# A change to a kernel

A Trainium2 kernel in raw Bass for eight cores. Each change is traced through the code before it is run; then its result is given, and at the end why.

## The inputs

From the reference program:

~~~python
kernel_name = 'mk_hybrid_d1_jaxref_r8_c9af60'
~~~

The reference program's inputs, by name, type and shape, before any split over the cores:

~~~text
L0_attn_a_hidden_states: float32 [8, 256, 128]
L0_attn_a_in_proj_w: float32 [512, 128]
L0_attn_a_conv_w: float32 [256, 1, 4]
L0_attn_a_conv_b: float32 [256]
L0_attn_a_A_log: float32 [4]
L0_attn_a_dt_w: float32 [4, 256]
L0_attn_a_dt_b: float32 [4]
L0_attn_a_B_w: float32 [256, 256]
L0_attn_a_C_w: float32 [256, 256]
L0_attn_a_D: float32 [4]
L0_attn_a_ln_w: float32 [256]
L0_attn_a_ln_b: float32 [256]
L0_attn_a_out_proj_w: float32 [128, 256]
L0_attn_b_W_DQ: float32 [64, 8]
L0_attn_b_W_UQ: float32 [8, 64]
L0_attn_b_W_DKV: float32 [128, 8]
L0_attn_b_W_UKV: float32 [16, 128]
L0_attn_b_W_QR: float32 [64, 8]
L0_attn_b_W_KR: float32 [64, 8]
L0_attn_b_W_O: float32 [8, 8]
L0_attn_b_q_norm_w: float32 [8]
L0_attn_b_k_norm_w: float32 [8]
L0_ffn_shared_w1: float32 [512, 128]
L0_ffn_shared_w2: float32 [128, 512]
L0_ffn_experts_w1: float32 [8, 512, 128]
L0_ffn_experts_w2: float32 [8, 128, 512]
L0_ffn_gate_w: float32 [8, 128]
~~~

## The kernel

This version passes the check below. Parts that the changes do not touch are left out, as marked.

~~~python
from contextlib import ExitStack
import numpy as np
import concourse.bass as bass
from concourse import mybir
F32 = mybir.dt.float32
F32R = mybir.dt.float32r
BF16 = mybir.dt.bfloat16
U32 = mybir.dt.uint32
I32 = mybir.dt.int32
ALU = mybir.AluOpType
ACT = mybir.ActivationFunctionType
AX = mybir.AxisListType
CORES = 8
P = 128
LN_EPS = 1e-5
RMS_EPS = 1.1920929e-07
MASKED = -1e30
def hybrid_kernel(nc, x, front_w, mamba_w, moe_w, latent_w, low_w, w_o_t, out):
    C, D = x.shape[1], x.shape[2]
    T = C * P
    KI, NH, TAPS = 2, 4, 4
    DI = KI * P
    HP = DI // NH
# ... lines 24 to 27 left out
    H = 16
    HD = D // H
    HG = 4
    NG = H // HG
# ... lines 32 to 37 stand in the diff
    RING = 4
    assert C == 2 and D == P and HALF == T and NE == 8
    with ExitStack() as ctx:
        def sb(name, shape, dt=F32, stack=ctx):
            return stack.enter_context(nc.sbuf_tensor(name, shape, dt))
        def sem(name):
            return ctx.enter_context(nc.semaphore(name))
        PS = ctx.enter_context(nc.psum_tensor("PS", [P, 8, 512], F32))
        X = sb("X", [P, C, D])
        ident = sb("ident", [P, 2 * P])
        ln_st = sb("ln_st", [P, C, 6])
        ln_mv = sb("ln_mv", [P, C, 2])
# ... lines 50 to 57 stand in the diff
        head_of = sb("head_of", [P, H])
        head_in = sb("head_in", [P, 2 * HG])
        w_hi = sb("w_hi", [P, 1 + NE, 2, HID], F32R)
        w_lo = sb("w_lo", [P, 1 + NE, 2, HID], F32R)
# ... lines 62 to 82 left out
        small = sb("small", [HD, NSEC * HD])
        av = sb("av", [HD, HD])
        rep8 = sb("rep8", [HD, H, HD])
        wa_rep = sb("wa_rep", [P, NSEC * HD])
        w_all = sb("w_all", [P, NSEC + 1, HG, HD])
# ... lines 88 to 115 left out
        v_half, v, nabs, vp, q, u, lg, DT_s, la, AB = (sb(f"dt_{n}", [P, C, NH], stack=mamba)
                                                       for n in ("half", "v", "nabs", "vp", "q", "u", "lg", "DT", "la", "AB"))
# ... lines 118 to 124 left out
        dec = sb("dec", [P, NH, DEC], stack=mamba)
        mix = sb("mix", [P, NH, DEC], stack=mamba)
# ... lines 127 to 133 left out
        attn = ExitStack()
        xa_t = sb("xa_t", [P, T], stack=attn)
        sq = sb("sq", [P, TILES, 2 * HG * HD], stack=attn)
        ss = sb("ss", [P, TILES, 2, HG], stack=attn)
        k1 = sb("k1", [P, TILES, HG, HD], stack=attn)
        k2 = sb("k2", [P, TILES, HG, HD], stack=attn)
        q1 = sb("q1", [P, TILES, HG, HD], stack=attn)
        q_pad = sb("q_pad", [P, TILES, HG, SLOT], stack=attn)
# ... lines 142 to 150 stand in the diff
        o_r = sb("o_r", [P, 2, C, H // 2, HD], stack=attn)
        attn.close()
        s_x = sem("s_x"); s_front = sem("s_front"); s_mw = sem("s_mw"); s_aw = sem("s_aw"); s_out = sem("s_out")
        s_raw = [sem(f"s_raw{k}") for k in range(1 + NE)]
        s_hi_a = sem("s_hi_a"); s_w_lo = sem("s_w_lo")
        s_const = sem("s_const"); s_ident = sem("s_ident"); s_rep = sem("s_rep"); s_head_in = sem("s_head_in")
        s_mv = sem("s_mv"); s_ln_lg = sem("s_ln_lg"); s_rs = sem("s_rs"); s_xn = sem("s_xn")
        s_stats = sem("s_stats"); s_x1 = sem("s_x1"); s_xb = sem("s_xb")
        s_zero = sem("s_zero"); s_xn_ps = sem("s_xn_ps"); s_xnt_a = sem("s_xnt_a"); s_xnt_d = sem("s_xnt_d")
        s_xc_ps = sem("s_xc_ps"); s_z_ps = sem("s_z_ps");
        s_tap_row = sem("s_tap_row"); s_w_tap = sem("s_w_tap"); s_tap = sem("s_tap")
        s_z = sem("s_z"); s_zt_ps = sem("s_zt_ps"); s_zt = sem("s_zt"); s_wo = sem("s_wo");
        s_skip = sem("s_skip"); s_v_ps = sem("s_v_ps")
        s_turn_w = sem("s_turn_w"); s_xs = sem("s_xs"); s_ea = sem("s_ea")
        s_nabs = sem("s_nabs"); s_u = sem("s_u"); s_lg = sem("s_lg")
        s_la = sem("s_la"); s_ab = sem("s_ab"); s_b_ps = sem("s_b_ps"); s_c_ps = sem("s_c_ps")
        s_bt = sem("s_bt"); s_ct = sem("s_ct"); s_xdt = sem("s_xdt")
        s_ab_ps = sem("s_ab_ps"); s_dec = sem("s_dec"); s_g_ps = sem("s_g_ps"); s_mix = sem("s_mix")
        s_y_ps = sem("s_y_ps"); s_yst = sem("s_yst"); s_ymv = sem("s_ymv"); s_ylg = sem("s_ylg"); s_yrs = sem("s_yrs")
        s_ob_ps = sem("s_ob_ps"); s_gated = sem("s_gated"); s_gt_ps = sem("s_gt_ps"); s_gt = sem("s_gt"); s_gt_d = sem("s_gt_d"); s_o_ps = sem("s_o_ps")
        s_ss = sem("s_ss"); s_sslg = sem("s_sslg"); s_rr = sem("s_rr")
        def pair(name):
            return [sem(f"{name}{m}") for m in range(2)]
        m_xt_ps = sem("m_xt_ps"); m_xh = pair("m_xh"); m_xl = sem("m_xl"); m_xt = pair("m_xt")
        m_lg_ps = sem("m_lg_ps"); m_lg = pair("m_lg"); m_gap = pair("m_gap"); m_th = pair("m_th")
        m_gates = pair("m_gates"); m_gates_ps = sem("m_gates_ps"); m_gates_t = pair("m_gates_t")
        m_gates_d = pair("m_gates_d"); m_gb = [pair(f"m_gb{i}_") for i in range(2)]
        m_up = pair("m_up"); m_hi = pair("m_hi"); m_lo = pair("m_lo"); m_down = pair("m_down")
        m_gated = pair("m_gated"); m_acc = pair("m_acc"); m_acc_ps = pair("m_acc_ps"); m_res = pair("m_res")
        s_aw_ps = sem("s_aw_ps"); s_small = sem("s_small"); s_qrow = sem("s_qrow"); s_small2 = sem("s_small2")
        s_wrep = sem("s_wrep"); s_wall = sem("s_wall"); s_rowk = sem("s_rowk"); s_pads = sem("s_pads")
# ... lines 182 to 202 stand in the diff
            return PS[:, n % RING, cols] if n < UNITS - 1 else h_last[:, cols]
        DOWN_BANKS = (4, 6, 7, 5)
        def down_bank(e):
            return DOWN_BANKS[e % len(DOWN_BANKS)]
# ... lines 207 to 217 left out
        def projected(bank, n):
            return PS[:, bank:bank + n, :].rearrange("p i (c n) -> p (i c) n", c=C)[:, :, 0:(NSEC + 1) * HG * HD]
# ... lines 220 to 226 left out
        def wide(t, b, n):
            return part(t, b).rearrange("p t j e -> p (t j) e").unsqueeze(2).broadcast_to((P, TILES // 2 * HG, n, HD))
        @block.sync
        def _(sp):
            sp.dma_start(X[0:P // 2, :, :], x[0:P // 2]).then_inc(s_x, 16)
# ... lines 232 to 254 left out
            for m in range(2):
# ... lines 256 to 258 left out
                for i, (e0, e1) in enumerate(((0, 2), (2, NE))):
# ... lines 260 to 263 left out
            sp.dma_start(out[:, 0, :], X[:, 0, :]).then_inc(s_out, 16)
            sp.wait_ge(s_out, 16 * C)
        @block.gpsimd
        def _(pool):
            def take_low(k, part):
                pool.wait_ge(s_hi_a, 2 * k + part + 1)
                pool.tensor_tensor(w_lo[:, k, part, :], raw[:, k, part, :], w_hi[:, k, part, :].bitcast(F32),
                                   ALU.subtract).then_inc(s_w_lo, 1)
            def constants():
                pool.memset(ident[:, :], 0.0).then_inc(s_const, 1)
                pool.wait_ge(s_const, 1)
                pool.affine_select(out=ident[:, 0:P], in_=ident[:, 0:P], compare_op=ALU.not_equal, fill=1.0,
                                   base=0, pattern=[[-1, P]], channel_multiplier=1).then_inc(s_ident, 1)
                pool.memset(head_of[:, :], 1.0).then_inc(s_const, 1)
                pool.wait_ge(s_ident, 1)
                pool.tensor_copy(rep8[:, :, :], ident[0:HD, 0:HD].unsqueeze(1).broadcast_to((HD, H, HD))).then_inc(s_rep, 1)
                pool.wait_ge(s_const, 2)
                pool.affine_select(out=head_of[:, :], in_=head_of[:, :], compare_op=ALU.is_ge, fill=0.0,
                                   base=0, pattern=[[-HD, H]], channel_multiplier=1).then_inc(s_const, 1)
                pool.wait_ge(s_const, 3)
                pool.affine_select(out=head_of[:, :], in_=head_of[:, :], compare_op=ALU.is_ge, fill=0.0,
                                   base=HD - 1, pattern=[[HD, H]], channel_multiplier=-1).then_inc(s_const, 1)
                pool.wait_ge(s_const, 4)
                pool.tensor_tensor(head_in[:, :], head_of[:, 0:2 * HG], head_of[:, 2 * HG:H], ALU.add).then_inc(s_head_in, 1)
                pool.wait_ge(s_head_in, 1)
                pool.tensor_tensor(head_in[:, 0:HG], head_in[:, 0:HG], head_in[:, HG:2 * HG], ALU.add).then_inc(s_head_in, 1)
            def masks():
                pool.iota(iota_i[:, :], pattern=[[1, NE]], base=0, channel_multiplier=0).then_inc(s_const, 1)
# ... lines 292 to 301 stand in the diff
                for k in range(KI):
                    pool.tensor_scalar(skip_d[:, k, :], ident[:, 0:P], skip_s[:, k:k + 1], None, ALU.mult).then_inc(s_skip, 1)
            def turning_weights():
# ... lines 305 to 309 left out
            def output_weights():
                pool.wait_ge(s_mw, 16)
                pool.tensor_copy(turn_w[:, :, 2 * HEAD - NH:2 * HEAD], dt_w_s).then_inc(s_turn_w, 1)
                for t, by in ((wo_b, ln_bs_s), (wo_w, ln_ws_s)):
                    for k in range(KI):
                        pool.tensor_scalar(t[:, k, :], w_out_s[:, k, :], by[:, k:k + 1], None, ALU.mult).then_inc(s_wo, 1)
            def attention_weights():
                pool.wait_ge(s_wrep, 1)
                pool.wait_ge(s_head_in, 2)
                pool.tensor_tensor(w_all[:, 0:NSEC, :, :], wa_rep[:, :].rearrange("p (s e) -> p s e", s=NSEC).unsqueeze(2)
                                   .broadcast_to((P, NSEC, HG, HD)),
                                   head_in[:, 0:HG].unsqueeze(1).unsqueeze(3).broadcast_to((P, NSEC, HG, HD)),
                                   ALU.mult).then_inc(s_wall, 1)
                pool.wait_ge(s_wall, 1)
                pool.wait_ge(s_rowk, 1)
                pool.tensor_tensor(w_all[:, NSEC, :, :], w_all[:, 1, :, :], row_k[:, :, :], ALU.mult).then_inc(s_wall, 1)
# ... lines 326 to 335 stand in the diff
                pool.wait_ge(s_khi, b + 1)
                pool.tensor_tensor(slots(k_pad, b, 2, 1).bitcast(F32R), wide(k2, b, 1), slots(k_pad, b, 0, 1),
                                   ALU.subtract).then_inc(s_klo, 1)
            def query_low(b):
# ... lines 340 to 355 stand in the diff
            mamba_weights()
            masks()
            output_weights()
            for k in range(1 + NE):
                for part in range(2):
                    take_low(k, part)
# ... lines 362 to 380 stand in the diff
                act.preload_act_table_set("natural_log_exp_and_others")
            def ln_root(n):
                for c in range(C):
# ... lines 384 to 386 left out
                    act.activation(ln_rs(n, c), ln_lg[:, c:c + 1], ACT.Exp, scale=-0.5).then_inc(s_rs, 1)
            def round_high(k, part):
                act.wait_ge(s_raw[k], 16)
                act.copy(w_hi[:, k, part, :], raw[:, k, part, :]).then_inc(s_hi_a, 1)
            def mamba_act():
                act.dma_start(X[P // 2:P, :, :], x[P // 2:P]).then_inc(s_x, 16)
# ... lines 393 to 396 left out
                act.copy(xn_t[:, TAPS - 1:TAPS - 1 + P], PS[:, 0, 0:P]).then_inc(s_xnt_a, 1)
# ... lines 398 to 407 left out
                act.activation(u[:, :, :], nabs[:, :, :], ACT.Exp).then_inc(s_u, 1)
# ... lines 409 to 411 left out
                act.activation(ea[:, :], a_log_s, ACT.Exp).then_inc(s_ea, 1)
                act.wait_ge(s_la, 1)
                act.activation(AB[:, :, :], la[:, :, :], ACT.Exp, scale=-1.0).then_inc(s_ab, 1)
# ... lines 415 to 443 left out
            def moe_act(m):
# ... lines 445 to 455 left out
                if m == 0:
                    act.wait_ge(s_aw_ps, 3)
                    act.copy(wa_rep[:, :], PS[:, 2, 0:NSEC * HD]).then_inc(s_wrep, 1)
                act.wait_ge(m_xl, m + 1)
                act.copy(xt[:, :].rearrange("p (c t) -> p c t", c=C), turned).then_inc(m_xt[m], 1)
# ... lines 461 to 468 left out
            def attn_act():
# ... lines 470 to 472 left out
                act.copy(xa_t[:, rows(0)], turned[:, 0, :]).then_inc(s_xat, 1)
# ... lines 474 to 480 left out
                def root(b):
                    act.wait_ge(s_sslg, b + 1)
                    act.activation(part(ss, b), part(ss, b), ACT.Exp, scale=-0.5).then_inc(s_rr, 1)
                def key_high(b):
                    act.wait_ge(s_k2, b + 1)
                    act.copy(slots(k_pad, b, 0, 2).bitcast(F32R), wide(k2, b, 2)).then_inc(s_khi, 1)
                def query_high(b):
                    act.wait_ge(s_q1, b + 1)
                    act.copy(slots(q_pad, b, 0, 3)[:, :, 0:3:2, :].bitcast(F32R), wide(q1, b, 2)).then_inc(s_qhi, 1)
                def value_columns(b):
# ... lines 491 to 514 stand in the diff
                value_columns(0)
                root(1)
# ... lines 517 to 552 stand in the diff
            moe_act(1)
            act.wait_ge(m_res[1], C)
            act.dma_start(out[:, 1, :], X[:, 1, :]).then_inc(s_out, 16)
        @block.tensor
        def _(pe):
            eye = ident[:, 0:P]
            def keep_clock(n, bank):
                for _ in range(n):
                    pe.matmul(PS[:, bank, :], still[:, 0:P], still[:, :], start=True, stop=True)
            def mamba_pe():
# ... lines 563 to 595 left out
                def turned_decays(half):
                    for h in (2 * half, 2 * half + 1):
                        for c in range(C):
                            at_ = (h % 2) * T + c * P
# ... lines 600 to 615 left out
                lanes = [slice(HP * i, HP * (i + 1)) for i in range(2)]
# ... lines 617 to 692 left out
            def moe_pe(m):
# ... lines 694 to 735 left out
                def logits_of_rows():
                    pe.wait_ge(m_xt[m], 1)
                    for c in range(C):
                        mm = pe.matmul(PS[:, 7, c * NE:(c + 1) * NE], xt[:, rows(c)], gate_w_s, start=True, stop=True)
# ... lines 740 to 768 left out
                for c in range(C):
                    pe.matmul(PS[:, 6 + c, 0:P], acc[:, rows(c)], eye, start=True, stop=False)
                for c in range(C):
# ... lines 772 to 778 stand in the diff
                    pe.transpose(turned[:, c, :], xn[:, c, :], eye).then_inc(s_xa_ps, 1)
                pe.wait_ge(s_wall, 2)
                for half in range(2):
# ... lines 782 to 790 stand in the diff
                    for c in range(C):
# ... lines 792 to 934 stand in the diff
                keep_clock(12, 6)
            mamba_pe()
            moe_pe(0)
# ... lines 938 to 940 left out
        def _(dve):
            def tile_stats(n, c):
                dve.bn_stats(ln_st[:, c, :], X[:, c, :]).then_inc(s_stats, 1)
                dve.wait_ge(s_stats, C * n + c + 1)
                dve.bn_aggr(ln_mv[:, c, :], ln_st[:, c, :]).then_inc(s_mv, 1)
            def normalise(n):
                for c in range(C):
                    dve.wait_ge(s_rs, C * n + c + 1)
                    dve.scalar_tensor_tensor(xn[:, c, :], X[:, c, :], ln_mv[:, c, 0:1], ln_rs(n, c).broadcast_to((P, D)),
                                             ALU.subtract, ALU.mult).then_inc(s_xn, 1)
            def convolution():
                dve.wait_ge(s_xc_ps, 1)
                dve.tensor_scalar(conv_o[:, :], PS[:, 3, 0:T], conv_w_s[:, 1, TAPS - 1:TAPS], conv_b_s[:, 1:2],
                                  ALU.mult, ALU.add).then_inc(s_tap, 1)
                for delay in range(1, TAPS):
                    dve.wait_ge(s_tap, delay)
                    dve.scalar_tensor_tensor(conv_o[:, delay:T], PS[:, 3, 0:T - delay],
                                             conv_w_s[:, 1, TAPS - 1 - delay:TAPS - delay], conv_o[:, delay:T],
                                             ALU.mult, ALU.add).then_inc(s_tap, 1)
            def step_sizes():
# ... lines 961 to 965 left out
                dve.scalar_tensor_tensor(nabs[:, :, :], v[:, :, :], -1.0, v[:, :, :], ALU.mult, ALU.min).then_inc(s_nabs, 1)
# ... lines 967 to 1064 left out
            def moe_dve(m):
# ... lines 1066 to 1145 left out
                for c in range(C):
                    dve.tensor_tensor(gy[:, NE % 2, rows(c)], gates_b[:, NE - 1, rows(c)], PS[:, down_bank(NE), rows(c)],
                                      ALU.mult).then_inc(m_gated[m], 1)
                for c in range(C):
                    dve.wait_ge(m_acc_ps[m], c + 1)
                    dve.tensor_tensor(X[:, c, :], X[:, c, :], PS[:, 6 + c, 0:P], ALU.add).then_inc(m_res[m], 1)
# ... lines 1152 to 1155 left out
            def attn_dve():
                normalise(2)
                dve.wait_ge(s_xa_ps, 2)
                dve.tensor_copy(xa_t[:, rows(1)], turned[:, 1, :]).then_inc(s_xat_d, 1)
                def mean_squares(b):
                    dve.wait_ge(s_sq, b + 1)
                    dve.tensor_reduce(part(ss, b).rearrange("p t s j -> p (t s j)"),
                                      sq[:, 4 * b:4 * b + 4, :].rearrange("p t (n e) -> p (t n) e", e=HD),
                                      AX.X, ALU.add).then_inc(s_ss, 1)
                def roots(b, s):
                    return part(ss, b)[:, :, s, :].unsqueeze(3).broadcast_to((P, TILES // 2, HG, HD))
                def keys(b):
                    dve.wait_ge(s_rr, b + 1)
                    dve.tensor_tensor(part(k1, b), section(b, NSEC), roots(b, 1), ALU.mult)
                    dve.tensor_tensor(part(q1, b), section(b, 0), roots(b, 0), ALU.mult).then_inc(s_q1, 1)
                def rotated(b):
                    dve.drain()
                    dve.tensor_tensor(part(k2, b), part(k1, b), section(b, 3), ALU.add).then_inc(s_k2, 1)
                def key_low(b):
# ... lines 1175 to 1212 stand in the diff
                    dve.wait_ge(s_or, half + 1)
                    dve.reciprocal(den[:, half], row_values(half)[:, :, :, HD]).then_inc(s_div, 1)
                def divided(half):
                    dve.wait_ge(s_div, 2 * half + 1)
                    dve.tensor_tensor(o_r[:, half], row_values(half)[:, :, :, 0:HD],
                                      den[:, half].unsqueeze(3).broadcast_to((P, C, H // 2, HD)), ALU.mult).then_inc(s_div, 1)
                def added(half):
                    dve.wait_ge(s_div, 2 * half + 2)
                    own = X[:, :, half * H // 2 * HD:(half + 1) * H // 2 * HD]
                    dve.tensor_tensor(own, own, o_r[:, half].rearrange("p c h e -> p c (h e)"), ALU.add).then_inc(s_ox, 1)
# ... lines 1223 to 1271 left out
~~~

## The check

Each version is built for the chip and then run in the instruction-level simulator with its race detector on. The run must end, and the outputs must be finite and agree with the reference within bounds. A version can fail by a data race, a semaphore race, a deadlock, NaN or inf, wrong values, a read of memory that it has not written, or a refusal by the build. The simulator fills memory that was never written with NaN and refuses most reads of bytes that still belong to an earlier tile.

## Change 1, to the kernel above

~~~diff
--- before.py
+++ after.py
@@ -32,6 +32,7 @@
     TILES = NG * C
     NSEC = 4
     SLOT = 32
+    BLOCKS = 3
     DEC = T + P
     N_LN = 4
     UNITS = 2 * (1 + NE)
@@ -50,8 +51,8 @@
         ln_lg = sb("ln_lg", [P, C])
         xn = sb("xn", [P, C, D])
         ident_b = sb("ident_b", [P, P], BF16)
-        mask_ts = sb("mask_ts", [P, 4, P], BF16)
-        mask_st = sb("mask_st", [P, 4, P], BF16)
+        mask_ts = sb("mask_ts", [P, BLOCKS, P], BF16)
+        mask_st = sb("mask_st", [P, C, P], BF16)
         still = sb("still", [P, 512], BF16)
         iota = sb("iota", [P, NE])
         iota_i = sb("iota_i", [P, NE], I32)
@@ -142,9 +143,8 @@
         k_pad = sb("k_pad", [P, TILES, HG, SLOT], stack=attn)
         v_pad = sb("v_pad", [P, TILES, HG, SLOT], stack=attn)
         q_t = sb("q_t", [P, 2, NG, T], F32R, stack=attn)
-        k_z = sb("k_z", [P, NG, HG, T], F32R, stack=attn)
-        k_t = sb("k_t", [P, NG, T], stack=attn)
-        neg_max = sb("neg_max", [P, NG, C, HG], stack=attn)
+        k_t = sb("k_t", [P, NG, T], F32R, stack=attn)
+        neg_max = sb("neg_max", [P, NG, HG, C], stack=attn)
         probs = sb("probs", [P, 3, HG, DEC], stack=attn)
         o_t = sb("o_t", [P, NG, T], stack=attn)
         den = sb("den", [P, 2, C, H // 2], stack=attn)
@@ -182,21 +182,26 @@
         s_xa_ps = sem("s_xa_ps"); s_xat = sem("s_xat"); s_xat_d = sem("s_xat_d"); s_qkvm_ps = sem("s_qkvm_ps"); s_sq = sem("s_sq")
         s_v = sem("s_v"); s_k2 = sem("s_k2"); s_q1 = sem("s_q1"); s_qhi = sem("s_qhi")
         s_qlo = sem("s_qlo"); s_khi = sem("s_khi"); s_klo = sem("s_klo"); s_kt_ps = sem("s_kt_ps"); s_qt_ps = sem("s_qt_ps")
-        s_qt = sem("s_qt"); s_kz_a = sem("s_kz_a"); s_klo_d = sem("s_klo_d"); s_kz_d = sem("s_kz_d"); s_kt1 = sem("s_kt1"); s_kt = sem("s_kt"); s_kz_p = sem("s_kz_p")
+        s_qt = sem("s_qt"); s_klo_d = sem("s_klo_d"); s_kt = sem("s_kt")
         s_seen = sem("s_seen"); s_m_ps = sem("s_m_ps"); s_max = sem("s_max")
-        s_nm = sem("s_nm"); s_q2_ps = sem("s_q2_ps"); s_q2 = sem("s_q2"); s_e_ps = sem("s_e_ps"); s_exp = sem("s_exp")
+        s_nm = sem("s_nm"); s_q2_ps = sem("s_q2_ps"); s_q2 = sem("s_q2"); s_q2_d = sem("s_q2_d"); s_e_ps = sem("s_e_ps"); s_exp = sem("s_exp")
         s_pv = sem("s_pv"); s_ot = sem("s_ot"); s_ot_d = sem("s_ot_d");
         s_ox = sem("s_ox"); s_or = sem("s_or"); s_div = sem("s_div")
         block = ctx.enter_context(nc.Block())
         EARLY = 4
         def rows(c):
             return slice(c * P, (c + 1) * P)
-        def m_banks(g):
-            return (0, 6) if g == 0 else (4, 2)
-        def e_banks(g):
-            return (0, 6) if g < NG - 1 else (4, 2)
-        def o_bank(g):
-            return 7 if g < NG - 1 else 3
+        M_BANKS = ((0, 1), (6, 7))
+        E_UNITS = (((0, 1), (3, 4)), ((2,), (5,)), ((3,), (3,)),
+                   ((0, 1), (4, 5)), ((2,), (3,)), ((3,), (4,)),
+                   ((2,), (5,)), ((3,), (3,)), ((0, 1), (4, 5)),
+                   ((2,), (3,)), ((0, 1), (4, 5)), ((3,), (3,)))
+        NU = len(E_UNITS) // NG
+        O_BANKS = (0, 1, 6, 7)
+        def strip(j):
+            return slice(SLOT * j, SLOT * (j + 1))
+        def causal(blocks):
+            return blocks.rearrange("p (k t) -> p k t", k=BLOCKS)[:, 0:BLOCKS:2, :]
         def chunks(n):
             return [slice(0, 2 * T)] if n < UNITS - 1 else [slice(0, T), slice(T, 2 * T)]
         def whole(n, cols):
@@ -292,10 +297,10 @@
                 pool.wait_ge(s_const, 5)
                 pool.wait_ge(s_zero, 3)
                 pool.tensor_copy(iota[:, :], iota_i[:, :]).then_inc(s_const, 1)
-                pool.affine_select(out=mask_ts[:, :, :], in_=mask_ts[:, :, :], compare_op=ALU.is_ge, fill=MASKED,
-                                   base=0, pattern=[[0, 4], [-1, P]], channel_multiplier=1).then_inc(s_const, 1)
+                pool.affine_select(out=mask_ts[:, 0:BLOCKS:2, :], in_=mask_ts[:, 0:BLOCKS:2, :], compare_op=ALU.is_ge, fill=MASKED,
+                                   base=0, pattern=[[0, C], [-1, P]], channel_multiplier=1).then_inc(s_const, 1)
                 pool.affine_select(out=mask_st[:, :, :], in_=mask_st[:, :, :], compare_op=ALU.is_ge, fill=MASKED,
-                                   base=0, pattern=[[0, 4], [1, P]], channel_multiplier=-1).then_inc(s_const, 1)
+                                   base=0, pattern=[[0, C], [1, P]], channel_multiplier=-1).then_inc(s_const, 1)
                 pool.tensor_copy(ident_b[:, :], ident[:, 0:P]).then_inc(s_const, 1)
             def mamba_weights():
                 pool.wait_ge(s_front, 2 * 16)
@@ -326,10 +331,9 @@
             def attention_pads():
                 pool.wait_ge(m_xt_ps, C)
                 pool.wait_ge(s_w_lo, 2 * (1 + NE))
-                pool.memset(k_z[:, :, :, :].bitcast(F32), 0.0).then_inc(s_pads, 1)
                 for pad in (q_pad, k_pad, v_pad):
                     pool.memset(pad[:, :, :, :], 0.0).then_inc(s_pads, 1)
-                pool.wait_ge(s_pads, 4)
+                pool.wait_ge(s_pads, 3)
                 pool.memset(k_pad[:, :, :, 3 * HD:3 * HD + 2], 1.0).then_inc(s_pads, 1)
                 pool.memset(v_pad[:, :, :, HD:HD + 1], 1.0).then_inc(s_pads, 1)
             def key_low(b):
@@ -340,16 +344,19 @@
                 pool.wait_ge(s_qhi, b + 1)
                 pool.tensor_tensor(slots(q_pad, b, 1, 1).bitcast(F32R), wide(q1, b, 1), slots(q_pad, b, 0, 1),
                                    ALU.subtract).then_inc(s_qlo, 1)
-            def keys_apart(g, heads_):
+            def maxima_apart(g):
+                maxima = neg_max[:, g, :, :].rearrange("p j c -> p c j")
+                nm_hi, nm_lo = (q_pad[:, C * g:C * (g + 1), :, 3 * HD + a] for a in range(2))
+                pool.wait_ge(s_max, 4 * (g + 1))
+                pool.tensor_copy(nm_hi.bitcast(F32R), maxima).then_inc(s_nm, 1)
+                pool.wait_ge(s_nm, 2 * g + 1)
+                pool.tensor_tensor(nm_lo.bitcast(F32R), maxima, nm_hi, ALU.subtract).then_inc(s_nm, 1)
+            def hide_future(u):
+                g, heads_ = u // NU, E_UNITS[u][0]
+                pool.wait_ge(s_exp, u + 1)
                 for j in heads_:
-                    lanes = slice(SLOT * j, SLOT * (j + 1))
-                    pool.tensor_copy(k_z[lanes, g, j, :], k_t[lanes, g, :]).then_inc(s_kz_p, 1)
-            def hide_future(g):
-                pairs = [[0, HG], [1, P]]
-                for c, at_ in enumerate((0, T)):
-                    pool.wait_ge(s_exp, 2 * g + c + 1)
-                    pool.affine_select(out=probs[:, g % 3, :, at_:at_ + P], in_=probs[:, g % 3, :, at_:at_ + P],
-                                       compare_op=ALU.is_ge, fill=0.0, base=0, pattern=pairs,
+                    seen = causal(probs[:, g % 3, j, :])
+                    pool.affine_select(out=seen, in_=seen, compare_op=ALU.is_ge, fill=0.0, base=0, pattern=[[0, C], [1, P]],
                                        channel_multiplier=-1).then_inc(s_seen, 1)
             constants()
             turning_weights()
@@ -362,19 +369,21 @@
                 if k == NE - 1:
                     attention_weights()
             attention_pads()
-            pool.wait_ge(s_pads, 6)
+            pool.wait_ge(s_pads, 5)
             query_low(0)
             key_low(1)
             query_low(1)
             pool.wait_ge(s_qlo, 2)
-            pool.wait_ge(s_kt1, 1)
-            keys_apart(1, (2, 3))
-            pool.wait_ge(s_kt, 1)
-            keys_apart(2, (2, 3))
-            keys_apart(3, range(HG))
-            pool.wait_ge(s_kz_p, 8)
-            for g in range(NG - 1):
-                hide_future(g)
+            maxima_apart(0)
+            maxima_apart(1)
+            hide_future(0)
+            hide_future(1)
+            maxima_apart(2)
+            hide_future(2)
+            hide_future(3)
+            maxima_apart(3)
+            for u in range(4, NU * (NG - 1)):
+                hide_future(u)
         @block.scalar
         def _(act):
             def both_logs():
@@ -491,24 +500,25 @@
                     act.wait_ge(s_k2, b + 1)
                     act.copy(part(v_pad, b)[:, :, :, 0:HD], section(b, 2)).then_inc(s_v, 1)
                 def turned_keys(g):
-                    act.wait_ge(s_kt_ps, 1)
-                    for j in range(HG // 2):
-                        lanes = slice(SLOT * j, SLOT * (j + 1))
-                        act.copy(k_z[lanes, g, j, :], PS[lanes, 4, g * T:(g + 1) * T]).then_inc(s_kz_a, 1)
+                    act.wait_ge(s_kt_ps, g + 1)
+                    act.copy(k_t[:, g, :], PS[:, (4, 7)[g], 0:T]).then_inc(s_kt, 1)
                 def turned_queries(g):
-                    act.wait_ge(s_qt_ps, 1)
-                    act.copy(q_t[:, 0, g, :], PS[:, 7, g * T:(g + 1) * T]).then_inc(s_qt, 1)
+                    act.wait_ge(s_qt_ps, g + 1)
+                    act.copy(q_t[:, 0, g, :], PS[:, (5, 6)[g], 0:T]).then_inc(s_qt, 1)
                 def queries_out(g):
                     act.wait_ge(s_q2_ps, g + 1)
-                    act.copy(q_t[:, 1, g, :], PS[:, 3, 0:T]).then_inc(s_q2, 1)
-                def values_out(g):
-                    act.wait_ge(s_pv, g + 1)
-                    act.copy(o_t[:, g, :], PS[:, o_bank(g), 0:T]).then_inc(s_ot, 1)
+                    act.copy(q_t[:, 1, g, :], PS[:, 2, 0:T]).then_inc(s_q2, 1)
+                def weights(u):
+                    g, (heads_, banks) = u // NU, E_UNITS[u]
+                    act.wait_ge(s_e_ps, u + 1)
+                    act.activation(probs[:, g % 3, heads_[0]:heads_[-1] + 1, :],
+                                   PS[:, banks[0]:banks[-1] + 1, 0:DEC],
+                                   ACT.Exp).then_inc(s_exp, 1)
                 squares(0)
                 log(0)
                 root(0)
                 squares(1)
-                act.wait_ge(s_pads, 6)
+                act.wait_ge(s_pads, 5)
                 key_high(0)
                 query_high(0)
                 log(1)
@@ -517,36 +527,25 @@
                 turned_keys(0)
                 turned_queries(0)
                 turned_keys(1)
+                turned_queries(1)
                 key_high(1)
                 query_high(1)
                 value_columns(1)
-                act.wait_ge(s_kz_d, 2)
-                act.copy(k_t[P // 2:P, 1, :], PS[P // 2:P, 4, T:2 * T]).then_inc(s_kt1, 1)
-                turned_queries(1)
-                act.wait_ge(s_kt_ps, 2)
+                act.wait_ge(s_kt_ps, 3)
                 act.copy(k_t[:, 2:NG, :], PS[:, 5, :].rearrange("p (g t) -> p g t", g=2)).then_inc(s_kt, 1)
-                act.wait_ge(s_qt_ps, 2)
-                act.copy(q_t[:, 0, 2:NG, :], PS[:, 3, :].rearrange("p (g t) -> p g t", g=2)).then_inc(s_qt, 1)
-                act.wait_ge(s_kt, 1)
-                for j in range(HG // 2):
-                    lanes = slice(SLOT * j, SLOT * (j + 1))
-                    act.copy(k_z[lanes, 2, j, :], k_t[lanes, 2, :]).then_inc(s_kz_a, 1)
+                act.wait_ge(s_qt_ps, 3)
+                act.copy(q_t[:, 0, 2:NG, :], PS[:, 4, :].rearrange("p (g t) -> p g t", g=2)).then_inc(s_qt, 1)
                 queries_out(0)
                 for g in range(NG):
-                    if g >= 2:
-                        values_out(g - 2)
-                    wide_, narrow = e_banks(g)
                     if g >= 3:
                         act.wait_ge(s_pv, g - 2)
-                    act.wait_ge(s_e_ps, 2 * g + 1)
-                    act.activation(probs[:, g % 3, :, 0:T], PS[:, wide_:wide_ + 2, :].rearrange("p k (j t) -> p (k j) t", j=2),
-                                   ACT.Exp).then_inc(s_exp, 1)
+                    weights(NU * g)
+                    weights(NU * g + 1)
                     if g + 1 < NG - 1:
                         queries_out(g + 1)
-                    act.wait_ge(s_e_ps, 2 * g + 2)
-                    act.activation(probs[:, g % 3, :, T:DEC], PS[:, narrow, :].rearrange("p (j t) -> p j t", j=HG),
-                                   ACT.Exp).then_inc(s_exp, 1)
-                values_out(NG - 1)
+                    weights(NU * g + 2)
+                act.wait_ge(s_pv, NG)
+                act.copy(o_t[:, NG - 1, :], PS[:, O_BANKS[NG - 1], 0:T]).then_inc(s_ot, 1)
             mamba_act()
             moe_act(0)
             attn_act()
@@ -772,7 +771,6 @@
                     pe.wait_ge(m_gated[m], NE + c + 1)
                     pe.matmul(PS[:, 6 + c, 0:P], gy[:, NE % 2, rows(c)], eye, start=False, stop=True).then_inc(m_acc_ps[m], 1)
             def attn_pe():
-                halves = [slice(P // 2 * i, P // 2 * (i + 1)) for i in range(2)]
                 keep_clock(8, 0)
                 for c in range(C):
                     pe.wait_ge(s_xn, C * 2 + c + 1)
@@ -782,9 +780,8 @@
                     for c in range(C):
                         pe.wait_ge((s_xat, s_xat_d)[c], 1)
                         for i in (2 * half, 2 * half + 1):
-                            strip = slice(i * SLOT, (i + 1) * SLOT)
-                            mm = pe.matmul(PS[:, i, c * 2 * P:c * 2 * P + (NSEC + 1) * HG * HD], xa_t[strip, rows(c)],
-                                           w_all[strip, :, :, :].rearrange("p s j e -> p (s j e)"), start=True, stop=True)
+                            mm = pe.matmul(PS[:, i, c * 2 * P:c * 2 * P + (NSEC + 1) * HG * HD], xa_t[strip(i), rows(c)],
+                                           w_all[strip(i), :, :, :].rearrange("p s j e -> p (s j e)"), start=True, stop=True)
                     mm.then_inc(s_qkvm_ps, 1)
                 keep_clock(11, 5)
                 def turn_pad(pad, bank, at_, g):
@@ -792,143 +789,114 @@
                         mm = pe.transpose(PS[:, bank, at_ + c * P:at_ + (c + 1) * P],
                                           pad[:, C * g + c, :, :].rearrange("p j s -> p (j s)"), eye)
                     return mm
-                def first_mask(g):
-                    narrow = m_banks(g)[1]
-                    if g >= 2:
-                        pe.wait_ge(s_max, 2 * g - 1)
-                    pe.matmul(PS[:, narrow, :].rearrange("p (j t) -> p j t", j=HG), ident_b[:, :], mask_ts[:, :, :],
-                              start=True, stop=False)
-                def second_mask(g):
-                    wide = m_banks(g)[0]
-                    if g == 1:
-                        pe.wait_ge(s_kt, 1)
-                    if g >= 2:
-                        pe.wait_ge(s_max, 2 * g)
-                    for b in range(2):
-                        both = PS[:, wide + b, :].rearrange("p (j t) -> p j t", j=2)
-                        pe.matmul(both[:, :, P:T], ident_b[:, :], mask_ts[:, 0:2, :], start=True, stop=False)
-                def first_maxima(g):
-                    narrow = m_banks(g)[1]
-                    if g == 0:
-                        pe.wait_ge(s_kz_a, 2)
-                        pe.wait_ge(s_kz_d, 2)
-                    elif g == 1:
-                        pe.wait_ge(s_kz_a, 4)
-                        pe.wait_ge(s_kz_p, 2)
-                    elif g == 2:
-                        pe.wait_ge(s_kz_a, 6)
-                        pe.wait_ge(s_kz_p, 4)
-                    else:
-                        pe.wait_ge(s_kz_p, 8)
+                def maxima(g, pair):
+                    if g >= 1:
+                        pe.wait_ge(s_max, 4 * (g - 1) + 2 * (pair + 1))
+                    elif pair == 0:
+                        pe.wait_ge(s_v, 1)
+                    if g == 0 and pair == 1:
+                        pe.wait_ge(s_kt, 2)
+                        pe.wait_ge(s_qt, 2)
+                    heads_ = (2 * pair, 2 * pair + 1)
+                    banks = M_BANKS[pair]
+                    for b in banks:
+                        pe.matmul(PS[:, b, 0:DEC], ident_b[:, :], mask_ts[:, :, :].rearrange("p k t -> p (k t)"), start=True, stop=False)
+                    pe.wait_ge(s_kt, min(g, 2) + 1)
                     pe.wait_ge(s_qt, min(g, 2) + 1)
-                    pe.matmul(PS[:, narrow, :].rearrange("p (j t) -> p j t", j=HG), q_t[:, 0, g, 0:P], k_z[:, g, :, 0:P],
-                              start=False, stop=True).then_inc(s_m_ps, 1)
-                def second_maxima(g):
-                    wide = m_banks(g)[0]
-                    for c in range(C):
-                        for b in range(2):
-                            both = PS[:, wide + b, :].rearrange("p (j t) -> p j t", j=2)
-                            mm = pe.matmul(both[:, :, rows(c)], q_t[halves[b], 0, g, P:T],
-                                           k_z[halves[b], g, 2 * b:2 * b + 2, rows(c)], start=False, stop=c == C - 1)
+                    for j, b in zip(heads_, banks):
+                        pe.matmul(PS[:, b, 0:P], q_t[strip(j), 0, g, 0:P], k_t[strip(j), g, 0:P], start=False, stop=False)
+                    for j, b in zip(heads_, banks):
+                        mm = pe.matmul(PS[:, b, P:DEC], q_t[strip(j), 0, g, P:T], k_t[strip(j), g, :], start=False, stop=True)
                     mm.then_inc(s_m_ps, 1)
                 def queries_less_max(g):
                     pe.wait_ge(s_nm, 2 * (g + 1))
                     if g >= 1:
                         pe.wait_ge(s_q2, g)
                     else:
+                        pe.wait_ge(s_v, 2)
+                    turn_pad(q_pad, 2, 0, g).then_inc(s_q2_ps, 1)
+                def scores(u):
+                    g, (heads_, banks) = u // NU, E_UNITS[u]
+                    if g < NG - 1:
+                        pe.wait_ge(s_q2, g + 1)
+                    else:
+                        pe.wait_ge(s_q2_d, 1)
+                    if u >= 2:
+                        pe.wait_ge(s_exp, u - 1)
+                    else:
+                        pe.wait_ge(s_v, 2)
+                        pe.wait_ge(s_kt, 3)
                         pe.wait_ge(s_qt, 3)
-                    turn_pad(q_pad, 3, 0, g).then_inc(s_q2_ps, 1)
-                def scores(g):
-                    wide, narrow = e_banks(g)
-                    pe.wait_ge(s_q2, g + 1)
-                    if g == 0:
-                        pe.wait_ge(s_max, 2)
-                    elif g < NG - 1:
-                        pe.wait_ge(s_exp, 2 * g - 1)
-                    else:
-                        pe.wait_ge(s_max, 2 * NG)
                     masked = g == NG - 1
-                    for i in range(2):
-                        for b in range(2):
-                            mm = pe.matmul(PS[:, wide + b, i * T:(i + 1) * T], k_z[halves[b], g, 2 * b + i, 0:P],
-                                           q_t[halves[b], 1, g, :], start=i == 0, stop=not masked and i == 1)
+                    for j, b in zip(heads_, banks):
+                        pe.matmul(PS[:, b, 0:T], k_t[strip(j), g, 0:P], q_t[strip(j), 1, g, :], start=True, stop=False)
+                    for j, b in zip(heads_, banks):
+                        mm = pe.matmul(PS[:, b, T:DEC], k_t[strip(j), g, P:T], q_t[strip(j), 1, g, P:T], start=False,
+                                       stop=not masked)
                     if masked:
-                        for b in range(2):
-                            mm = pe.matmul(PS[:, wide + b, :].rearrange("p (j t) -> p j t", j=2)[:, :, 0:P], ident_b[:, :],
-                                           mask_st[:, 0:2, :], start=False, stop=True)
-                    mm.then_inc(s_e_ps, 1)
-                    if 0 < g < NG - 1:
-                        pe.wait_ge(s_exp, 2 * g)
-                    for j in range(HG):
-                        mm = pe.matmul(PS[:, narrow, j * P:(j + 1) * P], k_z[:, g, j, P:T], q_t[:, 1, g, P:T], start=j == 0,
-                                       stop=not masked and j == HG - 1)
-                    if masked:
-                        mm = pe.matmul(PS[:, narrow, :].rearrange("p (j t) -> p j t", j=HG), ident_b[:, :], mask_st[:, :, :],
-                                       start=False, stop=True)
+                        for b in banks:
+                            mm = pe.matmul(causal(PS[:, b, 0:DEC]), ident_b[:, :], mask_st[:, :, :], start=False, stop=True)
                     mm.then_inc(s_e_ps, 1)
                 def values(g):
-                    if 0 < g < NG - 1:
-                        pe.wait_ge(s_ot, g)
+                    pe.wait_ge(s_max, 4 * NG - 2 if g < 2 else 4 * NG)
+                    if g < NG - 1:
+                        pe.wait_ge(s_seen, HG * (g + 1))
+                    else:
+                        pe.wait_ge(s_exp, NU * NG)
                     for c in range(C):
-                        if g < NG - 1:
-                            pe.wait_ge(s_seen, 2 * g + c + 1)
-                        else:
-                            pe.wait_ge(s_exp, 2 * g + c + 1)
                         for j in range(HG):
-                            strip = slice(SLOT * j, SLOT * (j + 1))
-                            mm = pe.matmul(PS[strip, o_bank(g), c * P:T], v_pad[:, C * g + c, j, :],
+                            mm = pe.matmul(PS[strip(j), O_BANKS[g], c * P:T], v_pad[:, C * g + c, j, :],
                                            probs[:, g % 3, j, c * T:c * P + T], start=c == 0, stop=c == C - 1)
                     mm.then_inc(s_pv, 1)
-                def turn_keys(half):
-                    pe.wait_ge((s_klo_d, s_klo)[half], 1)
-                    turn_pad(k_pad, 4 + half, 0, 2 * half)
-                    turn_pad(k_pad, 4 + half, T, 2 * half + 1).then_inc(s_kt_ps, 1)
-                def turn_queries(half):
-                    pe.wait_ge(s_qlo, half + 1)
-                    turn_pad(q_pad, (7, 3)[half], 0, 2 * half)
-                    turn_pad(q_pad, (7, 3)[half], T, 2 * half + 1).then_inc(s_qt_ps, 1)
-                turn_keys(0)
-                turn_queries(0)
-                pe.wait_ge(s_v, 1)
-                first_mask(0)
-                second_mask(0)
-                keep_clock(2, 5)
-                first_maxima(0)
-                second_maxima(0)
-                turn_keys(1)
-                pe.wait_ge(s_v, 2)
-                turn_queries(1)
-                first_mask(1)
-                first_maxima(1)
-                second_mask(1)
-                second_maxima(1)
+                pe.wait_ge(s_klo_d, 1)
+                for g in range(2):
+                    turn_pad(k_pad, (4, 7)[g], 0, g).then_inc(s_kt_ps, 1)
+                pe.wait_ge(s_qlo, 1)
+                for g in range(2):
+                    turn_pad(q_pad, (5, 6)[g], 0, g).then_inc(s_qt_ps, 1)
+                maxima(0, 0)
+                maxima(0, 1)
+                maxima(1, 0)
+                pe.wait_ge(s_klo, 1)
+                for g in range(2, NG):
+                    mm = turn_pad(k_pad, 5, (g - 2) * T, g)
+                mm.then_inc(s_kt_ps, 1)
+                pe.wait_ge(s_qlo, 2)
+                for g in range(2, NG):
+                    mm = turn_pad(q_pad, 4, (g - 2) * T, g)
+                mm.then_inc(s_qt_ps, 1)
+                maxima(1, 1)
                 queries_less_max(0)
-                first_mask(2)
-                first_maxima(2)
+                maxima(2, 0)
                 scores(0)
-                second_mask(2)
-                second_maxima(2)
+                scores(1)
+                maxima(2, 1)
                 queries_less_max(1)
-                first_mask(3)
-                first_maxima(3)
-                scores(1)
-                second_mask(3)
-                second_maxima(3)
+                scores(2)
+                maxima(3, 0)
+                scores(3)
+                maxima(3, 1)
+                scores(4)
                 queries_less_max(2)
+                scores(5)
                 values(0)
-                scores(NG - 2)
-                queries_less_max(NG - 1)
-                values(NG - 3)
-                scores(NG - 1)
-                values(NG - 2)
-                values(NG - 1)
+                scores(6)
+                scores(7)
+                queries_less_max(3)
+                scores(8)
+                values(1)
+                scores(9)
+                scores(10)
+                values(2)
+                scores(11)
+                values(3)
                 for half in range(2):
                     for i in range(2):
                         g = 2 * half + i
-                        if g == NG - 2:
-                            pe.wait_ge(s_ot_d, 1)
+                        if g < NG - 1:
+                            pe.wait_ge(s_ot_d, max(g + 1, 2))
                         else:
-                            pe.wait_ge(s_ot, min(g + 1, NG - 1))
+                            pe.wait_ge(s_ot, 1)
                         for c in range(C):
                             mm = pe.transpose(PS[:, 4 * half + c, i * P:(i + 1) * P], o_t[:, g, rows(c)], eye)
                     mm.then_inc(s_or, 1)
@@ -1175,38 +1143,31 @@
                     dve.wait_ge(s_khi, b + 1)
                     dve.tensor_tensor(slots(k_pad, b, 2, 1).bitcast(F32R), wide(k2, b, 1), slots(k_pad, b, 0, 1),
                                       ALU.subtract).then_inc(s_klo_d, 1)
-                def turned_keys(g, heads_):
-                    dve.wait_ge(s_kt_ps, 1)
-                    for j in heads_:
-                        lanes = slice(SLOT * j, SLOT * (j + 1))
-                        dve.tensor_copy(k_z[lanes, g, j, :], PS[lanes, 4, g * T:(g + 1) * T]).then_inc(s_kz_d, 1)
+                def greatest(g, pair):
+                    dve.wait_ge(s_m_ps, 2 * g + pair + 1)
+                    scored = PS[:, M_BANKS[pair][0]:M_BANKS[pair][1] + 1, 0:DEC]
+                    heads_ = slice(2 * pair, 2 * pair + 2)
+                    dve.tensor_reduce(neg_max[:, g, heads_, 0], scored[:, :, 0:P], AX.X, ALU.max, negate=True).then_inc(s_max, 1)
+                    dve.tensor_reduce(neg_max[:, g, heads_, 1], scored[:, :, P:DEC], AX.X, ALU.max, negate=True).then_inc(s_max, 1)
+                def values_out(g):
+                    dve.wait_ge(s_pv, g + 1)
+                    dve.tensor_copy(o_t[:, g, :], PS[:, O_BANKS[g], 0:T]).then_inc(s_ot_d, 1)
                 mean_squares(0)
                 keys(0)
                 rotated(0)
                 mean_squares(1)
-                dve.wait_ge(s_pads, 6)
+                dve.wait_ge(s_pads, 5)
                 key_low(0)
-                turned_keys(0, (2, 3))
                 keys(1)
                 rotated(1)
                 for g in range(NG):
-                    wide_, narrow = m_banks(g)
-                    dve.wait_ge(s_m_ps, 2 * g + 1)
-                    dve.tensor_reduce(neg_max[:, g, 0, :], PS[:, narrow, :].rearrange("p (j t) -> p j t", j=HG), AX.X, ALU.max,
-                                      negate=True).then_inc(s_max, 1)
-                    dve.wait_ge(s_m_ps, 2 * g + 2)
-                    dve.tensor_reduce(neg_max[:, g, 1, :], PS[:, wide_:wide_ + 2, :].rearrange("p k (j t) -> p (k j) t", j=2),
-                                      AX.X, ALU.max, negate=True).then_inc(s_max, 1)
-                    dve.wait_ge(s_max, 2 * (g + 1))
-                    nm_hi, nm_lo = (q_pad[:, C * g:C * (g + 1), :, 3 * HD + a] for a in range(2))
-                    dve.scalar_tensor_tensor(nm_hi.bitcast(F32R), neg_max[:, g, :, :], 1.0, neg_max[:, g, :, :],
-                                             ALU.mult, ALU.max).then_inc(s_nm, 1)
-                    dve.wait_ge(s_nm, 2 * g + 1)
-                    dve.tensor_tensor(nm_lo.bitcast(F32R), neg_max[:, g, :, :], nm_hi, ALU.subtract).then_inc(s_nm, 1)
+                    for pair in range(2):
+                        greatest(g, pair)
+                values_out(0)
                 dve.wait_ge(s_q2_ps, NG)
-                dve.tensor_copy(q_t[:, 1, NG - 1, :], PS[:, 3, 0:T]).then_inc(s_q2, 1)
-                dve.wait_ge(s_pv, NG - 1)
-                dve.tensor_copy(o_t[:, NG - 2, :], PS[:, o_bank(NG - 2), 0:T]).then_inc(s_ot_d, 1)
+                dve.tensor_copy(q_t[:, 1, NG - 1, :], PS[:, 2, 0:T]).then_inc(s_q2_d, 1)
+                values_out(1)
+                values_out(2)
                 def row_values(half):
                     return PS[:, 4 * half:4 * half + C, 0:2 * P].rearrange("p c (h e) -> p c h e", e=SLOT)
                 def sums(half):
~~~

### Trace

1. The hunks in order.
- `BLOCKS = 3` is new. `mask_ts` goes from 4 to 3 blocks, `mask_st` from 4 to C = 2.
- `k_z` (16 KiB per partition) is gone. `k_t` becomes F32R, and `neg_max` swaps to [g, head, chunk].
- Four `s_kz*`/`s_kt1` semaphores go and `s_q2_d` comes. Bank tables `M_BANKS`, `E_UNITS`, `O_BANKS` and helpers `strip`, `causal` appear.
- Pool: masks on blocks 0 and 2, five pad memsets, `maxima_apart`, and `hide_future` per unit.
- Activation: `k_t` and `q_t` copies, `weights(u)`, and one o_t copy.
- Tensor: `maxima(g, pair)`, `scores(u)`, `values(g)`, and a new order.
- Vector: `greatest`, `values_out`, `s_q2_d`.

2. Masks. Blocks 0 and 2 get the triangle, and block 1 (chunk 1 queries against chunk 0 keys) must be plain zero. Pool waits `s_zero, 3` before selecting in place. The clearing lines are left out; the select previously read all blocks, so block 1 was initialised too. Other users of the masks in unseen lines cannot be judged.

3. Pads. Three memsets give `s_pads` 3, the two ones-memsets give 5, and all three printed readers now wait 5. The count agrees.

4. Turned keys and queries. k(0), k(1) go to banks 4, 7; q(0), q(1) to banks 5, 6. Activation copies after `s_kt_ps, g + 1` and `s_qt_ps, g + 1`, giving `s_kt` 1, 2 and `s_qt` 1, 2. Later k(2), k(3) fill bank 5 and q(2), q(3) fill bank 4. Could those overwrite uncopied data? `maxima(0, 0)` and `maxima(0, 1)` have already waited `s_kt` 2 and `s_qt` 2 on the same queue, so both banks are read out. `s_kt_ps` reaches 3 with one increment, matching `act.wait_ge(s_kt_ps, 3)`.

5. Is `k_t` a full substitute for `k_z`? `turn_pad` puts head j in partitions 32j..32j+31. Each score matmul takes `strip(j)` from both operands, so the contraction covers that head alone. Start partitions 0, 32, 64, 96 are legal row tiles. `k_t` is fully written before use: groups 0 and 1 singly, `2:NG` together. Both operands are F32R.

6. Row tiles sharing a bank. The PSUM page of the Trainium skill says two TensorE writes from different row tiles must not meet in one bank. In `maxima`, heads 0, 1 use banks 0, 1 and heads 2, 3 use banks 6, 7, so one bank carries one strip plus the full-height mask. In `scores`, a two-head unit has two banks. Reuse by another head is behind an `s_exp` wait. No two strips are concurrent in a bank.

7. `maxima` flags. The mask matmul with start=True writes columns 0:384, then 0:128 and 128:384 accumulate with start=False. The bank's only start is the first, so nothing clears a partial sum. Bank release: (0,0) waits `s_v, 1`, which follows the last reads of projection banks 0, 1; (0,1) waits `s_kt`, `s_qt` 2 for banks 7, 6. (1,0) waits `s_max` 2, (1,1) waits 4, (2,0) waits 6, (3,1) waits 12. `greatest` increments twice per pair in the same order, so each number is exactly the previous reader of those banks.

8. Negated maxima. `s_m_ps` counts pairs, and `2 * g + pair + 1` runs 1 to 8 in PE order. Pool waits `s_max` 4, 8, 12, 16. `maxima` permutes to [P, c, j], matching the q_pad slice [P, 2, 4]. The low part waits `2 * g + 1` on `s_nm`, so Pool's own read of `nm_hi` is fenced. Could the write hit q_pad while PE still turns it? The chain s_qt_ps, s_qt, s_m_ps, s_max orders the first turn before it. Pool touches only SBUF here.

9. Bank 2. `queries_less_max(0)` waits `s_v, 2`, after the second half's last reads of banks 2 and 3. Later ones wait `s_q2` 1, 2, 3. Activation supplies those in the g = 0 and g = 1 trips; the fourth group is copied by Vector under `s_q2_d`, which units 9 to 11 wait for.

10. Unit banks by hand, waiting `s_exp >= u - 1` (units through u-2 read).
- u0: 3, 4; u1: 5. Guarded by `s_v` 2, `s_qt` 3, `s_kt` 3.
- u2: 3 after u0. u3: 4, 5 after u0, u1. u4: 3 after u2. u5: 4 after u3. u6: 5 after u3.
- u7: 3 after u4. u8: 4, 5 after u5, u6. u9: 3 after u7. u10: 4, 5 after u8. u11: 3 after u9.

No unit shares a bank with its immediate predecessor, so PE writes never meet Activation's read.

11. Weights layout. Columns 0:256 hold key chunk 0 and 256:384 hold key chunk 1 against queries 128:256. `causal` picks blocks 0 and 2, the two diagonal blocks. `hide_future` adds one per head: units 0..2 give 4, 3..5 give 8, 6..8 give 12, equal to `HG * (g + 1)`. Group 3 is masked on PE, so its `s_exp` 12 wait suffices. Slot 0 is rewritten at g = 3 behind `s_pv` 1.

12. Does an order close a cycle? PE needs `s_nm` 6 after `scores(4)`; Pool first needs `s_exp` 2, already available from u0, u1. PE needs `s_nm` 8 after `scores(7)`; Pool needs u2, u3 before it, also issued. `values(0)` needs hide(2), available before maxima_apart(3). Activation's `queries_out(2)` follows weights(4), and PE issues scores(4) before that turn. Vector waits `s_pv` 1 before the fourth query copy, and `values(0)` precedes `queries_less_max(3)`. Nothing circles.

13. Output banks 0, 1, 6, 7. Groups 0, 1 wait `s_max` 14, the last pair-0 reduction; groups 2, 3 wait 16. Final transposes for half 0 write banks 0, 1: `max(g + 1, 2)` waits until both are copied. Half 1 writes banks 4, 5, last read by u10, covered by `s_exp` 12. `keep_clock(12, 6)` follows `s_ot_d` 3, so bank 6 is free. All four o_t groups are written: three by Vector, one by Activation.

14. Memory shift. Dropping `k_z` moves `probs`, `neg_max` and `o_t` down inside the attention stack. Their first writes come after attention scores exist, hence after the mamba results that feed X. The early-written pads are allocated before the removed tensor and keep their addresses.

15. Weighing. The riskiest new access is the reuse of banks 3, 4, 5 by twelve units, closed by `pe.wait_ge(s_exp, u - 1)`; next is the half-0 transpose over banks 0, 1, closed by `max(g + 1, 2)`. The residual doubt is unseen use of the narrower masks. The forecast is a pass.

Verdict before the run: it passes the check (chance of passing: 83 in 100).

### Result

The version passed the check. It also gave the right result on a Trainium2 chip.

## Why change 1 passed

A near version failed with a data race:

~~~text
PsumBankConflict: PSUM bank conflict (core 0): PE WRITE(PS) and the earlier DVE READ(PS) both use PSUM bank 1, partitions 0-31, and nothing orders them: the earlier instruction is DVE instruction #151 and engine PE is only synchronized with DVE instructions through #150.
Prior Instruction I-1892 : DVE TensorCopy wait:S[s_pv]>=2 out=[dt.float32@o_t_set+256:[[1024, 128], [1, 256]]] in=[dt.float32@PS_set+512:[[4096, 128], [1, 256]]]  update:S[s_ot_d]++1
[cut]
~~~

From that version to this one:

~~~diff
--- before.py
+++ after.py
@@ -193,8 +193,8 @@
             return slice(c * P, (c + 1) * P)
         M_BANKS = ((0, 1), (6, 7))
-        E_UNITS = (((0, 1), (2, 4)), ((2,), (5,)), ((3,), (2,)),
-                   ((0, 1), (4, 5)), ((2,), (2,)), ((3,), (4,)),
-                   ((0, 1), (2, 5)), ((2,), (4,)), ((3,), (2,)),
-                   ((0, 1), (4, 5)), ((2,), (2,)), ((3,), (4,)))
+        E_UNITS = (((0, 1), (3, 4)), ((2,), (5,)), ((3,), (3,)),
+                   ((0, 1), (4, 5)), ((2,), (3,)), ((3,), (4,)),
+                   ((2,), (5,)), ((3,), (3,)), ((0, 1), (4, 5)),
+                   ((2,), (3,)), ((0, 1), (4, 5)), ((3,), (3,)))
         NU = len(E_UNITS) // NG
         O_BANKS = (0, 1, 6, 7)
@@ -508,10 +508,10 @@
                 def queries_out(g):
                     act.wait_ge(s_q2_ps, g + 1)
-                    act.copy(q_t[:, 1, g, :], PS[:, 3, 0:T]).then_inc(s_q2, 1)
+                    act.copy(q_t[:, 1, g, :], PS[:, 2, 0:T]).then_inc(s_q2, 1)
                 def weights(u):
                     g, (heads_, banks) = u // NU, E_UNITS[u]
                     act.wait_ge(s_e_ps, u + 1)
                     act.activation(probs[:, g % 3, heads_[0]:heads_[-1] + 1, :],
-                                   PS[:, banks[0]:banks[-1] + 1:max(banks[-1] - banks[0], 1), 0:DEC],
+                                   PS[:, banks[0]:banks[-1] + 1, 0:DEC],
                                    ACT.Exp).then_inc(s_exp, 1)
                 squares(0)
@@ -815,5 +815,5 @@
                     else:
                         pe.wait_ge(s_v, 2)
-                    turn_pad(q_pad, 3, 0, g).then_inc(s_q2_ps, 1)
+                    turn_pad(q_pad, 2, 0, g).then_inc(s_q2_ps, 1)
                 def scores(u):
                     g, (heads_, banks) = u // NU, E_UNITS[u]
@@ -895,5 +895,5 @@
                         g = 2 * half + i
                         if g < NG - 1:
-                            pe.wait_ge(s_ot_d, g + 1)
+                            pe.wait_ge(s_ot_d, max(g + 1, 2))
                         else:
                             pe.wait_ge(s_ot, 1)
@@ -1166,5 +1166,5 @@
                 values_out(0)
                 dve.wait_ge(s_q2_ps, NG)
-                dve.tensor_copy(q_t[:, 1, NG - 1, :], PS[:, 3, 0:T]).then_inc(s_q2_d, 1)
+                dve.tensor_copy(q_t[:, 1, NG - 1, :], PS[:, 2, 0:T]).then_inc(s_q2_d, 1)
                 values_out(1)
                 values_out(2)
~~~

The place that the near version got wrong is bank 1 at the end of `attn_pe`. `O_BANKS = (0, 1, 6, 7)` puts group 1's output in bank 1. The first half of the final transposes writes `PS[:, 4 * half + c, ...]`, so banks 0 and 1, for every g it handles. Group 0's pair (c = 0 and 1) therefore already writes bank 1, which Vector must first empty with `values_out(1)`.

The near version waited `s_ot_d, g + 1`, so only 1 for g = 0. That covers `values_out(0)` reading bank 0. The message names the pair left open: a PE write, and the DVE `TensorCopy` that waits `S[s_pv]>=2` and reads `PS_set+512`, which is bank 1. It increments `s_ot_d`, and PE was synchronized only through #150 while this copy is #151.

`max(g + 1, 2)` makes the first transpose wait for both copies. Half 1 writes banks 4 and 5, which hold no group output; their last reader, unit 10, lies behind `pe.wait_ge(s_exp, NU * NG)` in `values(3)`.

The deciding rule is in the message, and the Trainium skill's PSUM page has the same one: engines must be kept apart by bank and quadrant. The new version passed the check and was right on the chip.

The trace in hindsight. The forecast was right. Step 13 decided it: it ties the half-0 writes to banks 0 and 1 and the wait to both copies. Step 15 ranked that access second, behind the unit banks.

Step 9 is false in "Activation supplies those in the g = 0 and g = 1 trips": `queries_out(0)` stands before the loop and gives `s_q2` 1; the g = 0 trip gives 2 and the g = 1 trip gives 3. Its conclusion stands.

Step 14 overlooks the masks in "keep their addresses". If addresses follow the order of allocation, as that step assumes, `mask_ts` and `mask_st` come before the mamba and attention tensors and are now 256 and 512 bytes per partition smaller. The pads then move down too, but by the same amount as the mamba tensors, so what overlies what there does not change through it.

Step 2 on the clearing of the masks, and steps 7 and 9 on which projection banks `section` reads, rest on left-out lines. The pass settles for the check the doubt about unseen uses of the narrower masks.

To carry over. When per-group results move to separate PSUM banks, check for each write that reuses them that its wait counts the copies out of every bank it touches, not only the copy of the group it reads.
